# A change to a kernel

A Trainium2 kernel in raw Bass for eight cores. Each change is traced through the code before it is run; then its result is given, and at the end why.

## The inputs

From the reference program:

~~~python
kernel_name = 'mk_prb_d1_jaxref_1024_a71427'
def setup_inputs(seed: int = 0):
    np.random.seed(seed)
    _w = jnp.asarray
    def _L0_attn_setup():
        import jax, jax.numpy as jnp
        import numpy as np
        H = 1024
        NH = 16
        HD = H // NH
        key = jax.random.key(seed)
        ks = jax.random.split(key, 9)
        s = 0.02
        return {'hidden_states': jax.random.normal(ks[0], (2, 2048, H), dtype=jnp.float32), 'Wq': jax.random.normal(ks[1], (H, H), dtype=jnp.float32) * s, 'bq': jnp.zeros((H,), dtype=jnp.float32), 'Wk': jax.random.normal(ks[2], (H, H), dtype=jnp.float32) * s, 'bk': jnp.zeros((H,), dtype=jnp.float32), 'Wv': jax.random.normal(ks[3], (H, H), dtype=jnp.float32) * s, 'bv': jnp.zeros((H,), dtype=jnp.float32), 'Wo': jax.random.normal(ks[4], (H, H), dtype=jnp.float32) * s, 'bo': jnp.zeros((H,), dtype=jnp.float32)}
    _L0_attn_in = _L0_attn_setup()
    def _L0_ffn_setup():
        import jax, jax.numpy as jnp
        import numpy as np
        B, N, D = (4, 2048, 1024)
        SPARSITY = 0.01
        key = jax.random.key(seed)
        k1, k2, k3 = jax.random.split(key, 3)
        x = jax.random.normal(k1, (B, N, D), dtype=jnp.float32)
        spatial = jax.random.normal(k2, (D, D), dtype=jnp.float32) * 0.02
        freq = jnp.fft.fft(spatial, axis=-1)
        k = int(D * SPARSITY)
        mag = jnp.abs(freq)
        kth = jax.lax.top_k(mag, k)[0][:, -1:]
        w_sparse = jnp.where(mag >= kth, freq, 0.0 + 0j)
        bias = jax.random.normal(k3, (D,), dtype=jnp.float32) * 0.01
        return {'x': x, 'w_freq_real': jnp.real(w_sparse).astype(jnp.float32), 'w_freq_imag': jnp.imag(w_sparse).astype(jnp.float32), 'bias': bias}
    _L0_ffn_in = _L0_ffn_setup()
    _d = {
        "L0_attn_hidden_states": _L0_attn_in["hidden_states"],
        "L0_attn_Wq": _L0_attn_in["Wq"],
        "L0_attn_bq": _L0_attn_in["bq"],
        "L0_attn_Wk": _L0_attn_in["Wk"],
        "L0_attn_bk": _L0_attn_in["bk"],
        "L0_attn_Wv": _L0_attn_in["Wv"],
        "L0_attn_bv": _L0_attn_in["bv"],
        "L0_attn_Wo": _L0_attn_in["Wo"],
        "L0_attn_bo": _L0_attn_in["bo"],
        "L0_ffn_w_freq_real": _L0_ffn_in["w_freq_real"],
        "L0_ffn_w_freq_imag": _L0_ffn_in["w_freq_imag"],
        "L0_ffn_bias": _L0_ffn_in["bias"],
    }
    _x0 = _d["L0_attn_hidden_states"]
    _d["L0_attn_hidden_states"] = jax.random.normal(jax.random.fold_in(jax.random.key(seed), 1), (8, 4096, 1024), dtype=_x0.dtype)
    del _x0
    return _d
~~~

## The kernel

This version passes the check below.

~~~python
import contextlib
import numpy as np
import concourse.bass as bass
import concourse.mybir as mybir
from concourse.bass_utils import run_bass_kernel_spmd
F32 = mybir.dt.float32
F16 = mybir.dt.float16
AF = mybir.ActivationFunctionType
ALU = mybir.AluOpType
T = 4096
D = 1024
NPAIR = 8
NG = 64
NST = 16
NSTEP = NG * NST
NTT = T // 128
NP = 5
LN64 = float(np.log(64.0))
SLOTS_A_STEP = 2.65
CREDIT_MAX = 3.5
CHORE_A_STEP = 0.6
NXH = 7
AHEAD = 5
FIRST_F = 20
EARLY_Q = (56, 57, 58, 59)
def pair_of(g):
    return g // 8
def d1_kinds(cp):
    return [("D1", cp + 2 * c, a) for a in range(8) for c in range(2)]
def d2_kinds(r):
    return [("D2", r, b, pp) for b in range(2) for pp in range(2)]
class Plan:
    def __init__(self):
        self.jobs = []
        self.head = []
        self.slots = []
        self.done = []
        self.chores = []
        self.chore_ord = {}
        self.z_at = {}
        self.tail = []
        self.fil_ord = {}
        self.con_ord = {}
        self.where = {}
        self.bank = {}
        self.before = {}
        self.last_bank = 1
        self.holder = [None, None]
        self._build()
    @staticmethod
    def n_slots(kind):
        return {"V": 16, "F": 9, "D1": 4, "D2": 8, "O1": 6, "O2": 2}.get(kind[0], 8)
    @staticmethod
    def cost(kind):
        return 0.5 if kind[0] in ("V", "D2") else 1.0
    def _begin(self, kind):
        self.jobs.append(kind)
        j = len(self.jobs) - 1
        self.where[kind] = j
        self.bank[j] = 1 - self.last_bank
        if kind[0] != "Z":
            self.last_bank = self.bank[j]
        self.before[j] = self.holder[self.bank[j]]
        self.holder[self.bank[j]] = j
        return j
    def _end(self, j):
        if self.jobs[j][0] != "Z":
            self.fil_ord[j] = len(self.fil_ord)
        self.con_ord[j] = len(self.con_ord)
    def _build(self):
        for b in range(8):
            here = []
            for kind in ([("K", 0, b)] + ([("Q", b)] if b < 2 else [])
                         + [("V", 0, 2 * b), ("V", 0, 2 * b + 1)]):
                j = self._begin(kind)
                self._end(j)
                here.append(j)
            self.head.append(here)
        todo = []
        dft = []
        for cp in range(2):
            todo += [("U", cp, a, i) for a in range(8) for i in range(6 if cp else 4)]
            dft += d1_kinds(cp)
            for c in range(2):
                todo += [("W", cp + 2 * c, i) for i in range(10)]
                dft += d2_kinds(cp + 2 * c)
        back = dft + [("V", 1, b) for b in range(16)]
        back += [("F", r) for r in range(FIRST_F)]
        back += [("V", 2, b) for b in range(16)]
        back += [("F", r) for r in range(FIRST_F, 64)]
        back += [("V", 3, b) for b in range(16)]
        first = []
        ended_at, chore_at = {}, {}
        now, at, credit, time = None, 0, 0.0, 0.0
        def job_ready(kind, s):
            if kind[0] == "D1":
                cp = kind[1] % 2
                return chore_at.get(("U", cp, kind[2], 5 if cp else 3), s) < s - 2
            if kind[0] == "D2":
                return chore_at.get(("W", kind[1], 9), s) < s - 3
            if kind[0] == "Q" and kind[1] in EARLY_Q:
                return ended_at.get(("V", 3, 15), s) < s
            return True
        def chore_ready(c, s):
            if c[0] == "U":
                if c[2] >= 2:
                    need = [("D1", c[1], c[2] - 2), ("D1", c[1] + 2, c[2] - 2)]
                else:
                    need = d1_kinds(0)[-4:] if c[1] else []
                n = 8 * c[1] + c[2]
                if n >= 9 and ended_at.get(("D2", 2, 1, 1), s) > s - 4:
                    return False
                if n >= 2 and chore_at.get(("U", *divmod(n - 2, 8), 1), s) > s - 4:
                    return False
            else:
                need = d1_kinds(c[1] % 2)
                if c[1] >= 2:
                    need = need + d2_kinds(c[1] - 2)
                elif c[1] == 1:
                    need = need + d2_kinds(2)
            return all(ended_at.get(k, s) < s for k in need)
        for s in range(NSTEP):
            g, d = divmod(s, NST)
            p, qs = divmod(g, 8)
            if d == 0:
                if g == 48:
                    first += [("K", 7, 0), ("K", 7, 1)] + [("Q", i) for i in EARLY_Q]
                    back += [("O1", i) for i in range(64)]
                if g + 2 < NG and g + 2 not in EARLY_Q:
                    first.append(("Q", g + 2))
                if p < 6 or (p == 6 and qs >= 2):
                    first.append(("K", p + 1, qs))
            if p == 7 and qs >= 1 and d == 4:
                back = [("O2", 8 * (qs - 1) + i) for i in range(8)] + back
            if s >= NST - 1:
                credit = min(credit + SLOTS_A_STEP, CREDIT_MAX)
                time = min(time + CHORE_A_STEP, 1.5)
            mine = []
            while todo and chore_ready(todo[0], s) and time > 0.0:
                c = todo.pop(0)
                time -= 0.7 if c[0] == "W" and c[2] < 6 else 0.42
                chore_at[c] = s
                self.chore_ord[c] = len(self.chore_ord)
                mine.append(c)
            self.chores.append(mine)
            here, ended = [], []
            while now is not None or first or back:
                if now is None:
                    pick = next((q for q in (first, back) if q and job_ready(q[0], s)), None)
                    if pick is None:
                        break
                    now, at = self._begin(pick.pop(0)), 0
                kind = self.jobs[now]
                if credit < self.cost(kind):
                    break
                credit -= self.cost(kind)
                here.append((now, at))
                at += 1
                if at == self.n_slots(kind):
                    self._end(now)
                    ended.append(now)
                    ended_at[kind] = s
                    now = None
            self.slots.append(here)
            self.done.append(ended)
            if d == 0 and g >= 1:
                self.z_at[s] = self._begin(("Z", g - 1))
                self._end(self.z_at[s])
        assert not todo
        assert now is None or self.jobs[now][0][0] == "O"
        self.open_at_end = (now, at)
        self.z_last = self._begin(("Z", NG - 1))
        self._end(self.z_last)
        if now is not None:
            self._end(now)
            self.tail.append(now)
        for kind in back + [("O2", 56 + i) for i in range(8)]:
            j = self._begin(kind)
            self._end(j)
            self.tail.append(j)
        self.ended_at = ended_at
        self.rows = [k for k in self.jobs if k[0] in ("F", "O1", "O2")]
        self.row_of = {k: n for n, k in enumerate(self.rows)}
        assert len(self.rows) == 192
        for r in range(64):
            assert self.row_of[("F", r)] + NXH <= self.row_of[("O1", r)]
            assert self.row_of[("O1", r)] + NXH <= self.row_of[("O2", r)]
        for g in range(2, NG):
            assert ended_at[("Q", g)] < NST * g - 2
        for p in range(1, 8):
            assert ended_at[("K", p, 7)] < 8 * NST * p - 2
        for v in range(1, 4):
            for i in range(16):
                assert ended_at[("V", v, i)] < 16 * NST * v + i - 2
def build_nc():
    plan = Plan()
    jobs = plan.jobs
    nc = bass.Bass("TRN2", target_bir_lowering=False, dynamic_dma_scratch_size=8192)
    x_d = nc.dram_tensor("x", [T, D], F32, kind="ExternalInput").ap()
    wq_d = nc.dram_tensor("wq", [128, 8, 1024], F32, kind="ExternalInput").ap()
    wk_d = nc.dram_tensor("wk", [128, 8, 1024], F32, kind="ExternalInput").ap()
    wv_d = nc.dram_tensor("wv", [128, 4, 2048], F32, kind="ExternalInput").ap()
    wo_d = nc.dram_tensor("wo", [128, 8, 1024], F32, kind="ExternalInput").ap()
    bqk_d = nc.dram_tensor("bqkT", [128, 16], F32, kind="ExternalInput").ap()
    bo_d = nc.dram_tensor("bo_row", [1, D], F32, kind="ExternalInput").ap()
    fb_d = nc.dram_tensor("fb_row", [1, D], F32, kind="ExternalInput").ap()
    bv_d = nc.dram_tensor("bv_row", [4, 512], F32, kind="ExternalInput").ap()
    wr_d = nc.dram_tensor("wr", [128, 8, 1024], F32, kind="ExternalInput").ap()
    wi_d = nc.dram_tensor("wi", [128, 8, 1024], F32, kind="ExternalInput").ap()
    tw_d = nc.dram_tensor("twid", [128, 6144], F16, kind="ExternalInput").ap()
    ident_d = nc.dram_tensor("ident", [128, 128], F16, kind="ExternalInput").ap()
    eb_d = nc.dram_tensor("eb", [128, 128], F16, kind="ExternalInput").ap()
    one_d = nc.dram_tensor("ones", [128, 64], F16, kind="ExternalInput").ap()
    out_d = nc.dram_tensor("out", [T, D], F32, kind="ExternalOutput").ap()
    part_d = nc.dram_tensor("part_scr", [64, 128, 512], F32, kind="Internal").ap()
    def sb(name, cols, dt=F16):
        return nc.alloc_sbuf_tensor(name, [128, cols], dt).ap()
    XNT = sb("xnt", 8 * T)
    SL = sb("slots", 9 * 4096)
    KB = sb("kbuf", 2 * 4096)
    QB = sb("qbuf", 3 * 512)
    PB = sb("pbuf", NP * 2048)
    PSB = sb("psum_p", 2 * 2048)
    WKB = sb("wkb", 2 * 1024)
    WQB = sb("wqb", 2 * 1024)
    WVB = sb("wvb", 2048)
    XH = sb("xh", NXH * 512, F32)
    RT = sb("rt", 512, F32)
    R16 = sb("r16", 16, F32)
    BVB = sb("bvb", 512)
    BZ = sb("bz", 1024)
    EB = sb("ebt", 128)
    ID = sb("identt", 128)
    ONE = sb("onest", 64)
    BQK = sb("bqkt", 16, F32)
    ST = sb("st", 2 * 12, F32)
    MV = sb("mv", 8 * 2, F32)
    LNV = sb("lnv", 8, F32)
    RSTD = sb("rstd", 8, F32)
    EPSB = sb("epsb", 1, F32)
    def slot(i):
        return SL[:, i * 4096:(i + 1) * 4096]
    def ot(p):
        return slot(8 if p == 0 else p - 1)
    def pbuf(s):
        return PB[:, (s % NP) * 2048:(s % NP + 1) * 2048]
    def psb(g):
        return PSB[:, (g % 2) * 2048:(g % 2 + 1) * 2048]
    def qbuf(g):
        if g in EARLY_Q:
            return WVB[:, (g - EARLY_Q[0]) * 512:(g - EARLY_Q[0] + 1) * 512]
        return QB[:, (g % 3) * 512:(g % 3 + 1) * 512]
    def kbuf(p):
        return KB[:, (p % 2) * 4096:(p % 2 + 1) * 4096]
    def xh(n):
        return XH[:, (n % NXH) * 512:(n % NXH + 1) * 512]
    MM = SL[:, 6 * 4096:8 * 4096]
    GB = SL[:, 2 * 4096:4 * 4096]
    TMP = SL[:, 4 * 4096:4 * 4096 + 2048]
    TW = SL[:, 4 * 4096 + 2048:6 * 4096]
    WB = [WVB, TMP]
    xh16 = XH.bitcast(F16)
    EO = [xh16[:, i * 512:(i + 1) * 512] for i in range(2)]
    UB = xh16[:, 1024:3072]
    x_a = SL[:, 2 * 4096:5 * 4096].bitcast(F32)
    XT = [x_a[:, i * 1024:(i + 1) * 1024] for i in range(6)]
    XN = [SL[:, 5 * 4096 + i * 1024:5 * 4096 + (i + 1) * 1024] for i in range(4)]
    def ub(c, a):
        return UB[:, ((a % 2) * 2 + c) * 512:((a % 2) * 2 + c + 1) * 512]
    def tw(r, cc):
        return TW[:, (2 * r + cc) * 768:(2 * r + cc + 1) * 768]
    def gq(c, q):
        return GB[:, c * 4096 + q * 1024:c * 4096 + (q + 1) * 1024]
    def vq(c, rho):
        return {0: gq(c, 0), 1: TMP[:, 0:1024], 2: gq(c, 1), 3: TMP[:, 1024:2048]}[rho]
    def part(ap, m):
        return ap.rearrange("p (c m k) -> p m c k", c=2, m=2)[:, m]
    ps = [nc.alloc_psum_tensor(f"pS{i}", [128, 1024], F32).ap() for i in range(2)]
    po = [nc.alloc_psum_tensor(f"pO{i}", [128, 512], F32).ap() for i in range(2)]
    pf = [nc.alloc_psum_tensor(f"pF{i}", [128, 512], F32).ap() for i in range(2)]
    ptr = po[1].bitcast(F16)
    with contextlib.ExitStack() as stack:
        def sem(name):
            return stack.enter_context(nc.semaphore(name))
        s_con = sem("consts_in")
        s_tw = sem("twiddles_in")
        s_x = [sem(f"x_in{i}") for i in range(6)]
        s_w = [sem(f"wf_in{i}") for i in range(2)]
        s_wk = [sem(f"wk_in{i}") for i in range(2)]
        s_wq = [sem(f"wq_in{i}") for i in range(2)]
        s_wv = sem("wv_in")
        s_wo = sem("wo_in")
        s_hl = [sem(f"half_in{i}") for i in range(NXH)]
        s_hs = [sem(f"half_out{i}") for i in range(NXH)]
        s_ms = sem("memsets")
        s_st = sem("stats")
        s_rs = sem("rstd")
        s_xn = sem("xn")
        s_tp = sem("transposed")
        s_xt = sem("xnt")
        s_dft = sem("dft_sums")
        s_id = sem("identity_in")
        s_bz = sem("bias_rows_in")
        s_sc = sem("scores")
        s_ex = sem("exps")
        s_pv = sem("pv")
        s_add = sem("adds")
        s_z = sem("sums")
        s_nrm = sem("norm")
        s_fil = sem("filler")
        s_con2 = sem("consumed")
        blk = stack.enter_context(nc.Block())
        def adds_at(s):
            g, d = divmod(s, NST)
            return g * (NST - 1) + max(d, 1)
        @blk.tensor
        def _(te):
            def transposes(t):
                te.wait_ge(s_xn, t + 1)
                if t >= 1:
                    te.wait_ge(s_xt, t)
                for j in range(8):
                    at = 512 * (j % 2) + j // 2
                    last = te.transpose(ptr[:, j * 128:(j + 1) * 128],
                                        XN[t % 4][:, at:at + 509:4], ID)
                last.then_inc(s_tp, 1)
            def filler(j, i):
                kind = jobs[j]
                b = pf[plan.bank[j]]
                if i == 0 and plan.before[j] is not None:
                    te.wait_ge(s_con2, plan.con_ord[plan.before[j]] + 1)
                end = i == plan.n_slots(kind) - 1
                if kind[0] == "K":
                    p, tb = kind[1:]
                    if i == 0 and tb == 0:
                        te.wait_ge(s_wk[p % 2], (p // 2 + 1) * 16)
                    w = WKB[:, (p % 2) * 1024 + i * 128:(p % 2) * 1024 + (i + 1) * 128]
                    mm = te.matmul(b, w, XNT[:, i * T + tb * 512:i * T + (tb + 1) * 512],
                                   start=(i == 0), stop=end)
                elif kind[0] == "Q":
                    p, tb = divmod(kind[1], 8)
                    if i == 0 and tb == 0:
                        te.wait_ge(s_wq[p % 2], (p // 2 + 1) * 16)
                    w = WQB[:, (p % 2) * 1024 + i * 128:(p % 2) * 1024 + (i + 1) * 128]
                    mm = te.matmul(b, w, XNT[:, i * T + tb * 512:i * T + (tb + 1) * 512],
                                   start=(i == 0), stop=end)
                elif kind[0] == "V":
                    v, tt = kind[1:]
                    if i == 0 and tt == 0:
                        te.wait_ge(s_wv, (v + 1) * 48)
                    t, k = 2 * tt + i // 8, i % 8
                    mm = te.matmul(b[:, (i // 8) * 256:(i // 8 + 1) * 256],
                                   XNT[:, k * T + t * 128:k * T + (t + 1) * 128],
                                   WVB[:, k * 256:(k + 1) * 256],
                                   start=(k == 0), stop=(k == 7), skip_group_check=True)
                elif kind[0] == "F":
                    t, h = divmod(kind[1], 2)
                    if i == 0 and kind[1] == 0:
                        te.wait_ge(s_con2, plan.con_ord[plan.where[("D2", 3, 1, 1)]] + 1)
                    if i < 8:
                        mm = te.matmul(b, XNT[:, i * T + t * 128:i * T + (t + 1) * 128],
                                       MM[:, i * 1024 + h * 512:i * 1024 + (h + 1) * 512],
                                       start=(i == 0), stop=False)
                    else:
                        mm = te.matmul(b, EB, BZ[:, h * 512:(h + 1) * 512], start=False, stop=True)
                elif kind[0] == "D1":
                    r, a = kind[1:]
                    m, cc = divmod(i, 2)
                    if i == 0:
                        te.wait_ge(s_tw, 16)
                        te.wait_ge(s_dft, plan.chore_ord[("U", r % 2, a, 5 if r % 2 else 3)] + 1)
                    u = ub(r // 2, a)
                    mm = te.matmul(b, u[:, (2 * m + cc) * 128:(2 * m + cc + 1) * 128],
                                   tw(r, cc)[:, m * 256:m * 256 + 512], start=(i == 0), stop=end)
                elif kind[0] == "D2":
                    r, nb, pp = kind[1:]
                    h, i2 = divmod(i, 4)
                    m, cc = divmod(i2, 2)
                    if i == 0:
                        te.wait_ge(s_dft, plan.chore_ord[("W", r, 9)] + 1)
                    v = vq(r // 2, 2 * pp + h)
                    col = cc * 512 + m * 256 + nb * 128
                    mm = te.matmul(b[:, h * 256:(h + 1) * 256], v[:, col:col + 128],
                                   tw(2 * pp + h, cc)[:, m * 256:(m + 1) * 256],
                                   start=(i2 == 0), stop=(i2 == 3), skip_group_check=True)
                else:
                    t, h = divmod(kind[1], 2)
                    first, count = (0, 6) if kind[0] == "O1" else (6, 2)
                    if i == 0:
                        te.wait_ge(s_wo, 16)
                        te.wait_ge(s_nrm, 3 * 48 if kind[0] == "O1" else 3 * (57 + t // 4))
                    c = first + i
                    mm = te.matmul(b, ot(c)[:, t * 128:(t + 1) * 128],
                                   XNT[:, c * T + h * 512:c * T + (h + 1) * 512],
                                   start=(i == 0), stop=end)
                if end:
                    mm.then_inc(s_fil, 1)
            def scores(u):
                g, kc = divmod(u, 32)
                p = pair_of(g)
                if kc == 0:
                    te.wait_ge(s_con2, plan.con_ord[plan.where[("Q", g)]] + 1)
                    if g % 8 == 0 and g > 0:
                        te.wait_ge(s_con2, plan.con_ord[plan.where[("K", p, 7)]] + 1)
                if g == 0 and kc % 4 == 0:
                    te.wait_ge(s_con2, plan.con_ord[plan.where[("K", 0, kc // 4)]] + 1)
                if u >= 2:
                    te.wait_ge(s_ex, u - 1)
                k, q, b = kbuf(p), qbuf(g), ps[u % 2]
                te.matmul(b[:, 0:512], k[0:64, kc * 128:(kc + 1) * 128], q[0:64, :],
                          start=True, stop=True)
                te.matmul(b[:, 512:1024], k[64:128, kc * 128:(kc + 1) * 128], q[64:128, :],
                          start=True, stop=True, tile_position=(64, 0)).then_inc(s_sc, 1)
            def values(u):
                g, kc = divmod(u, 32)
                p = pair_of(g)
                if kc == 0:
                    if g >= 2:
                        te.wait_ge(s_nrm, 3 * (g - 1))
                    if g == 1:
                        te.wait_ge(s_xt, NTT)
                if g % 16 == 0 and kc % 2 == 0:
                    te.wait_ge(s_con2, plan.con_ord[plan.where[("V", p // 2, kc // 2)]] + 1)
                v, b = slot(p)[:, kc * 128:(kc + 1) * 128], po[g % 2]
                e = pbuf(u // 2)[:, (u % 2) * 1024:(u % 2 + 1) * 1024]
                te.matmul(b[0:64, :], v[:, 0:64], e[:, 0:512], start=(kc == 0), stop=(kc == 31),
                          skip_group_check=True)
                mm = te.matmul(b[64:128, :], v[:, 64:128], e[:, 512:1024], start=(kc == 0),
                               stop=(kc == 31), tile_position=(0, 64), skip_group_check=True)
                if u % 2 == 1:
                    mm.then_inc(s_pv, 1)
            def sums(j):
                g = jobs[j][1]
                b, e = pf[plan.bank[j]], psb(g)
                te.wait_ge(s_con2, plan.con_ord[plan.before[j]] + 1)
                te.wait_ge(s_add, adds_at(NST * g + NST - 1))
                te.matmul(b[0:64, :], ONE, e[:, 0:512], start=True, stop=False, skip_group_check=True)
                te.matmul(b[64:128, :], ONE, e[:, 512:1024], start=True, stop=False,
                          tile_position=(0, 64), skip_group_check=True)
                te.matmul(b[0:64, :], ONE, e[:, 1024:1536], start=False, stop=True,
                          skip_group_check=True)
                te.matmul(b[64:128, :], ONE, e[:, 1536:2048], start=False, stop=True,
                          tile_position=(0, 64), skip_group_check=True).then_inc(s_z, 1)
            def step(s):
                if s + 1 < NSTEP:
                    scores(2 * s + 2)
                for j, i in plan.slots[s]:
                    filler(j, i)
                if s + 1 < NSTEP:
                    scores(2 * s + 3)
                elif s >= 0:
                    te.wait_ge(s_ex, 2 * NSTEP)
                if s >= 0:
                    values(2 * s)
                    values(2 * s + 1)
                if s in plan.z_at:
                    sums(plan.z_at[s])
            te.wait_ge(s_id, 16)
            for t in range(4):
                transposes(t)
            te.wait_ge(s_con, 3 * 16)
            te.wait_ge(s_bz, 2 * 16)
            for b in range(8):
                te.wait_ge(s_xt, 4 * b + 4)
                for j in plan.head[b]:
                    for i in range(plan.n_slots(jobs[j])):
                        filler(j, i)
                if b == 0:
                    scores(0)
                    scores(1)
                else:
                    step(2 * b - 1)
                if b < 7:
                    transposes(4 * b + 4)
                step(2 * b)
                if b < 7:
                    for t in range(4 * b + 5, 4 * b + 8):
                        transposes(t)
            for s in range(15, NSTEP):
                step(s)
            now, at = plan.open_at_end
            sums(plan.z_last)
            for j in plan.tail:
                for i in range(at if j == now else 0, plan.n_slots(jobs[j])):
                    filler(j, i)
        @blk.scalar
        def _(sc):
            sc.dma_start(out=ID, in_=ident_d).then_inc(s_id, 16)
            sc.dma_start(out=EB, in_=eb_d).then_inc(s_con, 16)
            sc.dma_start(out=ONE, in_=one_d).then_inc(s_con, 16)
            sc.dma_start(out=BQK, in_=bqk_d).then_inc(s_con, 16)
            def rstd(t):
                c = t % 8
                sc.wait_ge(s_st, 3 * (t + 1))
                sc.activation(LNV[:, c:c + 1], MV[:, 2 * c + 1:2 * c + 2], AF.Ln,
                              bias=EPSB).then_inc(s_rs, 1)
                sc.wait_ge(s_rs, 2 * t + 1)
                if t >= 8:
                    sc.wait_ge(s_xn, t - 7)
                sc.activation(RSTD[:, c:c + 1], LNV[:, c:c + 1], AF.Exp,
                              scale=-0.5).then_inc(s_rs, 1)
            def exps(u):
                s = u // 2
                if u % 2 == 0 and s >= NP:
                    sc.wait_ge(s_pv, s - NP + 1)
                    sc.wait_ge(s_add, adds_at(s - NP))
                sc.wait_ge(s_sc, u + 1)
                sc.activation(pbuf(s)[:, (u % 2) * 1024:(u % 2 + 1) * 1024], ps[u % 2], AF.Exp,
                              bias=-LN64, scale=0.125).then_inc(s_ex, 1)
            sc.wait_ge(s_ms, 2)
            rstd(0)
            rstd(1)
            for t in range(NTT):
                if t + 2 < NTT:
                    rstd(t + 2)
                sc.wait_ge(s_tp, t + 1)
                sc.activation(XNT.rearrange("p (j t) -> p j t", j=8)[:, :, t * 128:(t + 1) * 128],
                              ptr.rearrange("p (j t) -> p j t", j=8),
                              AF.Copy).then_inc(s_xt, 1)
                if t % 4 == 3:
                    exps(t - 3)
                    exps(t - 2)
                elif t % 4 == 0 and t >= 4:
                    exps(t - 2)
                    exps(t - 1)
            for u in range(30, 2 * NSTEP):
                exps(u)
        @blk.vector
        def _(v):
            v.memset(BZ, 0.0).then_inc(s_ms, 1)
            v.memset(EPSB, 1e-5).then_inc(s_ms, 1)
            def stats(t):
                x, c = XT[t % 6], t % 8
                v.wait_ge(s_x[t % 6], (t // 6 + 1) * 16)
                o = ST[:, (t % 2) * 12:(t % 2 + 1) * 12]
                v.bn_stats(o[:, 0:6], x[:, 0:512]).then_inc(s_st, 1)
                v.bn_stats(o[:, 6:12], x[:, 512:1024]).then_inc(s_st, 1)
                v.wait_ge(s_st, 3 * t + 2)
                if t >= 8:
                    v.wait_ge(s_xn, t - 7)
                v.bn_aggr(MV[:, 2 * c:2 * c + 2], o).then_inc(s_st, 1)
            def consume(j):
                kind, b = jobs[j], pf[plan.bank[j]]
                v.wait_ge(s_fil, plan.fil_ord[j] + 1)
                if kind[0] == "K":
                    p, tb = kind[1:]
                    op = v.tensor_scalar(kbuf(p)[:, tb * 512:(tb + 1) * 512], b,
                                         BQK[:, 8 + p:9 + p], None, ALU.add)
                elif kind[0] == "Q":
                    p = kind[1] // 8
                    op = v.tensor_scalar(qbuf(kind[1]), b, BQK[:, p:p + 1], None, ALU.add)
                elif kind[0] == "V":
                    g2, tt = kind[1:]
                    dst = SL[:, 2 * g2 * 4096:(2 * g2 + 2) * 4096].rearrange(
                        "p (r k c) -> p k r c", r=2, k=32)[:, 2 * tt:2 * tt + 2]
                    op = v.tensor_tensor(dst, b.rearrange("p (k r c) -> p k r c", k=2, r=2),
                                         BVB.rearrange("p (k r c) -> p k r c", k=2, r=2), ALU.add)
                elif kind[0] == "D1":
                    r, a = kind[1:]
                    q, cc = divmod(a, 2)
                    op = v.tensor_copy(gq(r // 2, q)[:, cc * 512:(cc + 1) * 512], b)
                elif kind[0] == "D2":
                    r, nb, pp = kind[1:]
                    jm = 2 * r + nb
                    dst = MM[:, jm * 1024:(jm + 1) * 1024].rearrange(
                        "p (k r) -> p r k", r=4)[:, 2 * pp:2 * pp + 2]
                    op = v.tensor_scalar_mul(dst, b.rearrange("p (r k) -> p r k", r=2), 1.0 / D)
                else:
                    n = plan.row_of[kind]
                    v.wait_ge(s_hl[n % NXH], (n // NXH + 1) * 16)
                    op = v.tensor_tensor(xh(n), b, xh(n), ALU.add)
                op.then_inc(s_con2, 1)
            def chore(c):
                n = plan.chore_ord[c]
                if n >= 1:
                    v.wait_ge(s_dft, n)
                if c[0] == "U":
                    cp, a, i = c[1:]
                    n = 8 * cp + a
                    ws = WB[n % 2].rearrange("p (m q c) -> p m q c", m=2, q=4)
                    if i == 0:
                        v.wait_ge(s_w[n % 2], 32 * (n // 2 + 1))
                    if i < 2:
                        if i == 0 and (cp or a >= 2):
                            prev = ("D1", cp + 2, a - 2) if a >= 2 else ("D1", 2, 6 + a)
                            v.wait_ge(s_fil, plan.fil_ord[plan.where[prev]] + 1)
                        op = v.tensor_tensor(EO[i].rearrange("p (m c) -> p m c", m=2),
                                             ws[:, :, i], ws[:, :, i + 2],
                                             ALU.subtract if cp else ALU.add)
                    elif cp == 0:
                        op = v.tensor_tensor(ub(i - 2, a), EO[0], EO[1],
                                             ALU.subtract if i == 3 else ALU.add)
                    else:
                        k, m = divmod(i - 2, 2)
                        op = v.tensor_tensor(ub(k, a)[:, m * 256:(m + 1) * 256],
                                             EO[0][:, m * 256:(m + 1) * 256],
                                             EO[1][:, (1 - m) * 256:(2 - m) * 256],
                                             ALU.add if k == m else ALU.subtract)
                else:
                    r, i = c[1:]
                    k = r // 2
                    t0, t1 = TMP[:, 0:1024], TMP[:, 1024:2048]
                    if i == 0 and r:
                        prev = ("D2", {2: 0, 1: 2, 3: 1}[r], 1, 1)
                        v.wait_ge(s_fil, plan.fil_ord[plan.where[prev]] + 1)
                    if i == 0:
                        v.wait_ge(s_con2, plan.con_ord[plan.where[("D1", r % 2 + 2, 7)]] + 1)
                    if i < 4:
                        lo, hi = gq(k, i // 2), gq(k, i // 2 + 2)
                        op = v.tensor_tensor(hi if i % 2 else (t1 if i else t0), lo, hi,
                                             ALU.subtract if i % 2 else ALU.add)
                    elif i < 6:
                        op = v.tensor_tensor(gq(k, i - 4), t0, t1,
                                             ALU.subtract if i == 5 else ALU.add)
                    else:
                        w, m = divmod(i - 6, 2)
                        op = v.tensor_tensor(part((t1 if w else t0), m), part(gq(k, 2), m),
                                             part(gq(k, 3), 1 - m),
                                             ALU.add if w == m else ALU.subtract)
                op.then_inc(s_dft, 1)
            def norm(j):
                g = jobs[j][1]
                p, qs = divmod(g, 8)
                v.wait_ge(s_z, g + 1)
                v.transpose(RT, pf[plan.bank[j]]).then_inc(s_con2, 1)
                v.wait_ge(s_con2, plan.con_ord[j] + 1)
                v.reciprocal(R16, RT[:, 0:512:32]).then_inc(s_nrm, 1)
                v.wait_ge(s_nrm, 3 * g + 1)
                v.transpose(RT.rearrange("p (b c) -> p b c", c=32),
                            R16.unsqueeze(2).to_broadcast([128, 16, 32])).then_inc(s_nrm, 1)
                v.wait_ge(s_nrm, 3 * g + 2)
                v.wait_ge(s_pv, NST * (g + 1))
                v.tensor_tensor(ot(p)[:, qs * 512:(qs + 1) * 512], po[g % 2], RT,
                                ALU.mult).then_inc(s_nrm, 1)
            def add(s):
                g, d = divmod(s, NST)
                if d == 1:
                    v.wait_ge(s_ex, 2 * s + 2)
                    if g >= 2:
                        v.wait_ge(s_z, g - 1)
                    v.tensor_tensor(psb(g), pbuf(s - 1), pbuf(s), ALU.add).then_inc(s_add, 1)
                elif d > 1:
                    v.wait_ge(s_ex, 2 * s + 2)
                    v.wait_ge(s_add, adds_at(s) - 1)
                    v.tensor_tensor(psb(g), psb(g), pbuf(s), ALU.add).then_inc(s_add, 1)
            def normed(t):
                c = t % 8
                v.wait_ge(s_rs, 2 * t + 2)
                if t >= 4:
                    v.wait_ge(s_tp, t - 3)
                v.tensor_scalar(XN[t % 4], XT[t % 6], MV[:, 2 * c:2 * c + 1], RSTD[:, c:c + 1],
                                ALU.subtract, ALU.mult).then_inc(s_xn, 1)
            def first_jobs(b):
                if b == 0:
                    v.wait_ge(s_con, 3 * 16)
                    v.wait_ge(s_wv, 48)
                for j in plan.head[b]:
                    consume(j)
            stats(0)
            stats(1)
            for t in range(NTT):
                b, k = divmod(t, 4)
                if t + 2 < NTT:
                    stats(t + 2)
                normed(t)
                if b and k == 1:
                    first_jobs(b - 1)
                if b and k == 3:
                    add(2 * b - 2)
                if b >= 2 and k == 0:
                    add(2 * b - 3)
            first_jobs(7)
            add(13)
            add(14)
            for s in range(15, NSTEP):
                add(s)
                for j in plan.done[s]:
                    if jobs[j][0] == "V" and jobs[j][2] == 0:
                        v.wait_ge(s_wv, (jobs[j][1] + 1) * 48)
                    consume(j)
                for c in plan.chores[s]:
                    chore(c)
                if s in plan.z_at:
                    norm(plan.z_at[s])
            norm(plan.z_last)
            for j in plan.tail:
                consume(j)
        @blk.sync
        def _(sp):
            for t in range(NTT):
                if t >= 6:
                    sp.wait_ge(s_xn, t - 5)
                sp.dma_start(out=XT[t % 6], in_=x_d[t * 128:(t + 1) * 128, :]).then_inc(s_x[t % 6], 16)
            sp.wait_ge(s_tp, NTT)
            sp.dma_start(out=TW, in_=tw_d).then_inc(s_tw, 16)
            def tile(d, r):
                return d[(r // 2) * 128:(r // 2 + 1) * 128, (r % 2) * 512:(r % 2 + 1) * 512]
            def load(n):
                kind, r = plan.rows[n]
                if n >= NXH:
                    sp.wait_ge(s_hs[n % NXH], (n // NXH) * 16)
                sp.dma_start(out=xh(n), in_=tile(x_d, r) if kind == "F" else part_d[r]
                             ).then_inc(s_hl[n % NXH], 16)
            sp.wait_ge(s_fil, plan.fil_ord[plan.where[("D1", 3, 7)]] + 1)
            for n in range(AHEAD):
                load(n)
            for n in range(192):
                if n + AHEAD < 192:
                    load(n + AHEAD)
                kind, r = plan.rows[n]
                sp.wait_ge(s_con2, plan.con_ord[plan.where[(kind, r)]] + 1)
                sp.dma_start(out=tile(out_d, r) if kind == "O2" else part_d[r], in_=xh(n)
                             ).then_inc(s_hs[n % NXH], 16)
            for b in range(NXH):
                sp.wait_ge(s_hs[b], len(range(b, 192, NXH)) * 16)
        @blk.gpsimd
        def _(gp):
            def fil(kind):
                return plan.fil_ord[plan.where[kind]] + 1
            def load_wf(n):
                w = WB[n % 2]
                if n == 0:
                    gp.wait_ge(s_fil, fil(("V", 0, 15)))
                elif n == 1:
                    gp.wait_ge(s_tp, NTT)
                elif n == 9:
                    gp.wait_ge(s_fil, fil(("D2", 2, 1, 1)))
                if n >= 2:
                    cp, a = divmod(n - 2, 8)
                    gp.wait_ge(s_dft, plan.chore_ord[("U", cp, a, 1)] + 1)
                gp.dma_start(out=w[:, 0:1024], in_=wr_d[:, n % 8, :]).then_inc(s_w[n % 2], 16)
                gp.dma_start(out=w[:, 1024:2048], in_=wi_d[:, n % 8, :]).then_inc(s_w[n % 2], 16)
            def load_wk(p):
                if p >= 2:
                    gp.wait_ge(s_fil, fil(("K", p - 2, 7)))
                gp.dma_start(out=WKB[:, (p % 2) * 1024:(p % 2 + 1) * 1024],
                             in_=wk_d[:, p, :]).then_inc(s_wk[p % 2], 16)
            def load_wq(p):
                if p >= 2:
                    gp.wait_ge(s_fil, fil(("Q", 8 * (p - 2) + 7)))
                gp.dma_start(out=WQB[:, (p % 2) * 1024:(p % 2 + 1) * 1024],
                             in_=wq_d[:, p, :]).then_inc(s_wq[p % 2], 16)
            def load_wv(j):
                if j >= 1:
                    gp.wait_ge(s_fil, fil(("V", j - 1, 15)))
                    gp.wait_ge(s_con2, plan.con_ord[plan.where[("V", j - 1, 15)]] + 1)
                if j == 1:
                    gp.wait_ge(s_dft, plan.chore_ord[("U", 1, 7, 1)] + 1)
                gp.dma_start(out=WVB, in_=wv_d[:, j, :]).then_inc(s_wv, 16)
                for i in range(2):
                    gp.dma_start(out=BVB[:, i * 256:(i + 1) * 256],
                                 in_=bv_d[j:j + 1, i * 256:(i + 1) * 256].partition_broadcast(128)
                                 ).then_inc(s_wv, 16)
            load_wk(0)
            load_wq(0)
            load_wv(0)
            gp.wait_ge(s_ms, 1)
            gp.dma_start(out=BZ[0:1, :], in_=bo_d).then_inc(s_bz, 16)
            gp.dma_start(out=BZ[1:2, :], in_=fb_d).then_inc(s_bz, 16)
            load_wk(1)
            load_wq(1)
            load_wk(2)
            for n in range(16):
                load_wf(n)
            load_wv(1)
            for p in range(7):
                if 3 <= p + 2 < 8:
                    load_wk(p + 2)
                if p + 1 >= 2:
                    load_wq(p + 1)
                if p in (1, 3):
                    load_wv((p + 3) // 2)
            gp.wait_ge(s_fil, max(fil(("Q", 57)), fil(("V", 3, 15)), fil(("K", 7, 1)), fil(("F", 63))))
            gp.dma_start(out=XNT.rearrange("p (j t) -> p j t", j=8)[:, :, 0:1024],
                         in_=wo_d).then_inc(s_wo, 16)
    return nc
def _host_constants():
    m = np.arange(256, dtype=np.float64)
    tw = np.zeros((4, 2, 128, 768), np.float64)
    for r in range(4):
        for cc in range(2):
            dd = np.arange(128, dtype=np.float64) + 128 * cc
            ang = 2.0 * np.pi * np.outer(dd, 4 * m + r) / D
            tw[r, cc] = np.concatenate([np.cos(ang), np.sin(ang), -np.cos(ang)], axis=1)
    eb = np.zeros((128, 128), np.float16)
    eb[0:2, :] = 1.0
    return {"twid": np.ascontiguousarray(
                tw.astype(np.float32).astype(np.float16).transpose(2, 0, 1, 3).reshape(128, 6144)),
            "ident": np.eye(128, dtype=np.float16), "eb": eb,
            "ones": np.ones((128, 64), np.float16)}
def kernel(L0_attn_hidden_states, L0_attn_Wq, L0_attn_bq, L0_attn_Wk,
           L0_attn_bk, L0_attn_Wv, L0_attn_bv, L0_attn_Wo, L0_attn_bo,
           L0_ffn_w_freq_real, L0_ffn_w_freq_imag, L0_ffn_bias):
    f = np.float32
    x = np.ascontiguousarray(np.asarray(L0_attn_hidden_states, f))
    j, q = np.divmod(np.arange(D), 128)
    feature = 4 * ((j % 2) * 128 + q) + j // 2
    def by_column(w, n):
        return np.ascontiguousarray(
            np.asarray(w, f).T[feature].reshape(8, 128, n, D // n).transpose(1, 2, 0, 3).reshape(128, n, 8 * D // n))
    bqkT = np.ascontiguousarray(np.concatenate(
        [np.asarray(L0_attn_bq, f).reshape(8, 128).T,
         np.asarray(L0_attn_bk, f).reshape(8, 128).T], axis=1))
    bv = np.asarray(L0_attn_bv, f).reshape(4, 1, 256)
    shared = {
        "wq": by_column(L0_attn_Wq, 8), "wk": by_column(L0_attn_Wk, 8),
        "wv": by_column(L0_attn_Wv, 4),
        "wo": np.ascontiguousarray(np.asarray(L0_attn_Wo, f).T.reshape(8, 128, D).transpose(1, 0, 2)),
        "bqkT": bqkT,
        "bo_row": np.asarray(L0_attn_bo, f).reshape(1, D),
        "fb_row": np.asarray(L0_ffn_bias, f).reshape(1, D),
        "bv_row": np.ascontiguousarray(np.broadcast_to(bv, (4, 2, 256)).reshape(4, 512)),
        "wr": np.ascontiguousarray(np.asarray(L0_ffn_w_freq_real, f)
                                   .reshape(8, 128, 8, 128).transpose(1, 2, 0, 3).reshape(128, 8, 1024)),
        "wi": np.ascontiguousarray(np.asarray(L0_ffn_w_freq_imag, f)
                                   .reshape(8, 128, 8, 128).transpose(1, 2, 0, 3).reshape(128, 8, 1024)),
        **_host_constants(),
    }
    in_maps = []
    for b in range(8):
        m = dict(shared)
        m["x"] = np.ascontiguousarray(x[b])
        in_maps.append(m)
    nc = build_nc()
    res = run_bass_kernel_spmd(nc, in_maps, core_ids=list(range(8)))
    out = np.stack([res.results[b]["out"] for b in range(8)], axis=0)
    return out.astype(np.float32)
~~~

## The check

Each version is built for the chip and then run in the instruction-level simulator with its race detector on. The run must end, and the outputs must be finite and agree with the reference within bounds. A version can fail by a data race, a semaphore race, a deadlock, NaN or inf, wrong values, a read of memory that it has not written, or a refusal by the build. The simulator fills memory that was never written with NaN and refuses most reads of bytes that still belong to an earlier tile.

## Change 1, to the kernel above

~~~diff
--- before.py
+++ after.py
@@ -19,6 +19,8 @@
 SLOTS_A_STEP = 2.65
 CREDIT_MAX = 3.5
 CHORE_A_STEP = 0.6
+POOL_A_STEP = 1.9
+ON_POOL = (0, 2, 4, 6, 8, 10, 12, 14)
 NXH = 7
 AHEAD = 5
 FIRST_F = 20
@@ -37,6 +39,7 @@
         self.done = []
         self.chores = []
         self.chore_ord = {}
+        self.pool_ord = {}
         self.z_at = {}
         self.tail = []
         self.fil_ord = {}
@@ -76,10 +79,12 @@
                 self._end(j)
                 here.append(j)
             self.head.append(here)
-        todo = []
+        todo, todo_pool = [], []
         dft = []
         for cp in range(2):
-            todo += [("U", cp, a, i) for a in range(8) for i in range(6 if cp else 4)]
+            for a in range(8):
+                mine = todo_pool if 8 * cp + a in ON_POOL else todo
+                mine += [("U", cp, a, i) for i in range(6 if cp else 4)]
             dft += d1_kinds(cp)
             for c in range(2):
                 todo += [("W", cp + 2 * c, i) for i in range(10)]
@@ -91,13 +96,16 @@
         back += [("V", 3, b) for b in range(16)]
         first = []
         ended_at, chore_at = {}, {}
-        now, at, credit, time = None, 0, 0.0, 0.0
+        now, at, credit, time, pool_time = None, 0, 0.0, 0.0, 0.0
         def job_ready(kind, s):
             if kind[0] == "D1":
                 cp = kind[1] % 2
                 return chore_at.get(("U", cp, kind[2], 5 if cp else 3), s) < s - 2
             if kind[0] == "D2":
                 return chore_at.get(("W", kind[1], 9), s) < s - 3
+            if kind[0] == "O1":
+                need = [("Q", i) for i in EARLY_Q] + [("V", 3, 15), ("K", 7, 1), ("F", 63)]
+                return all(ended_at.get(k, s) < s for k in need)
             if kind[0] == "Q" and kind[1] in EARLY_Q:
                 return ended_at.get(("V", 3, 15), s) < s
             return True
@@ -135,6 +143,12 @@
             if s >= NST - 1:
                 credit = min(credit + SLOTS_A_STEP, CREDIT_MAX)
                 time = min(time + CHORE_A_STEP, 1.5)
+                pool_time = min(pool_time + POOL_A_STEP, 2.0)
+            while todo_pool and chore_ready(todo_pool[0], s) and pool_time > 0.0:
+                c = todo_pool.pop(0)
+                pool_time -= 1.2 if c[1] and c[3] >= 2 else 2.2
+                chore_at[c] = s
+                self.pool_ord[c] = len(self.pool_ord)
             mine = []
             while todo and chore_ready(todo[0], s) and time > 0.0:
                 c = todo.pop(0)
@@ -166,7 +180,7 @@
             if d == 0 and g >= 1:
                 self.z_at[s] = self._begin(("Z", g - 1))
                 self._end(self.z_at[s])
-        assert not todo
+        assert not todo and not todo_pool
         assert now is None or self.jobs[now][0][0] == "O"
         self.open_at_end = (now, at)
         self.z_last = self._begin(("Z", NG - 1))
@@ -261,6 +275,7 @@
     WB = [WVB, TMP]
     xh16 = XH.bitcast(F16)
     EO = [xh16[:, i * 512:(i + 1) * 512] for i in range(2)]
+    EOP = [xh16[:, 3072 + i * 512:3072 + (i + 1) * 512] for i in range(2)]
     UB = xh16[:, 1024:3072]
     x_a = SL[:, 2 * 4096:5 * 4096].bitcast(F32)
     XT = [x_a[:, i * 1024:(i + 1) * 1024] for i in range(6)]
@@ -299,6 +314,7 @@
         s_tp = sem("transposed")
         s_xt = sem("xnt")
         s_dft = sem("dft_sums")
+        s_dfp = sem("dft_sums_pool")
         s_id = sem("identity_in")
         s_bz = sem("bias_rows_in")
         s_sc = sem("scores")
@@ -310,6 +326,12 @@
         s_fil = sem("filler")
         s_con2 = sem("consumed")
         blk = stack.enter_context(nc.Block())
+        def wait_first_sum(eng, cp, a, i):
+            c = ("U", cp, a, i)
+            if c in plan.pool_ord:
+                eng.wait_ge(s_dfp, plan.pool_ord[c] + 1)
+            else:
+                eng.wait_ge(s_dft, plan.chore_ord[c] + 1)
         def adds_at(s):
             g, d = divmod(s, NST)
             return g * (NST - 1) + max(d, 1)
@@ -368,7 +390,7 @@
                     m, cc = divmod(i, 2)
                     if i == 0:
                         te.wait_ge(s_tw, 16)
-                        te.wait_ge(s_dft, plan.chore_ord[("U", r % 2, a, 5 if r % 2 else 3)] + 1)
+                        wait_first_sum(te, r % 2, a, 5 if r % 2 else 3)
                     u = ub(r // 2, a)
                     mm = te.matmul(b, u[:, (2 * m + cc) * 128:(2 * m + cc + 1) * 128],
                                    tw(r, cc)[:, m * 256:m * 256 + 512], start=(i == 0), stop=end)
@@ -727,7 +749,7 @@
                     gp.wait_ge(s_fil, fil(("D2", 2, 1, 1)))
                 if n >= 2:
                     cp, a = divmod(n - 2, 8)
-                    gp.wait_ge(s_dft, plan.chore_ord[("U", cp, a, 1)] + 1)
+                    wait_first_sum(gp, cp, a, 1)
                 gp.dma_start(out=w[:, 0:1024], in_=wr_d[:, n % 8, :]).then_inc(s_w[n % 2], 16)
                 gp.dma_start(out=w[:, 1024:2048], in_=wi_d[:, n % 8, :]).then_inc(s_w[n % 2], 16)
             def load_wk(p):
@@ -745,12 +767,37 @@
                     gp.wait_ge(s_fil, fil(("V", j - 1, 15)))
                     gp.wait_ge(s_con2, plan.con_ord[plan.where[("V", j - 1, 15)]] + 1)
                 if j == 1:
-                    gp.wait_ge(s_dft, plan.chore_ord[("U", 1, 7, 1)] + 1)
+                    wait_first_sum(gp, 1, 7, 1)
                 gp.dma_start(out=WVB, in_=wv_d[:, j, :]).then_inc(s_wv, 16)
                 for i in range(2):
                     gp.dma_start(out=BVB[:, i * 256:(i + 1) * 256],
                                  in_=bv_d[j:j + 1, i * 256:(i + 1) * 256].partition_broadcast(128)
                                  ).then_inc(s_wv, 16)
+            def first_sums(cp, a, i):
+                n = plan.pool_ord[("U", cp, a, i)]
+                if n >= 1:
+                    gp.wait_ge(s_dfp, n)
+                n = 8 * cp + a
+                ws = WB[n % 2].rearrange("p (m q c) -> p m q c", m=2, q=4)
+                if i == 0:
+                    gp.wait_ge(s_w[n % 2], 32 * (n // 2 + 1))
+                if i < 2:
+                    if i == 0 and (cp or a >= 2):
+                        prev = ("D1", cp + 2, a - 2) if a >= 2 else ("D1", 2, 6 + a)
+                        gp.wait_ge(s_fil, plan.fil_ord[plan.where[prev]] + 1)
+                    op = gp.tensor_tensor(EOP[i].rearrange("p (m c) -> p m c", m=2),
+                                         ws[:, :, i], ws[:, :, i + 2],
+                                         ALU.subtract if cp else ALU.add)
+                elif cp == 0:
+                    op = gp.tensor_tensor(ub(i - 2, a), EOP[0], EOP[1],
+                                         ALU.subtract if i == 3 else ALU.add)
+                else:
+                    k, m = divmod(i - 2, 2)
+                    op = gp.tensor_tensor(ub(k, a)[:, m * 256:(m + 1) * 256],
+                                         EOP[0][:, m * 256:(m + 1) * 256],
+                                         EOP[1][:, (1 - m) * 256:(2 - m) * 256],
+                                         ALU.add if k == m else ALU.subtract)
+                op.then_inc(s_dfp, 1)
             load_wk(0)
             load_wq(0)
             load_wv(0)
@@ -760,8 +807,18 @@
             load_wk(1)
             load_wq(1)
             load_wk(2)
+            load_wf(0)
+            load_wf(1)
             for n in range(16):
-                load_wf(n)
+                cp, a = divmod(n, 8)
+                if n in ON_POOL:
+                    first_sums(cp, a, 0)
+                    first_sums(cp, a, 1)
+                if n + 2 < 16:
+                    load_wf(n + 2)
+                if n in ON_POOL:
+                    for i in range(2, 6 if cp else 4):
+                        first_sums(cp, a, i)
             load_wv(1)
             for p in range(7):
                 if 3 <= p + 2 < 8:
~~~

### Trace

1. The hunks in order.
   - Constants `POOL_A_STEP` and `ON_POOL` (even n from 0 to 14).
   - `Plan.pool_ord`; `todo` split into `todo` (odd n and all W) and `todo_pool` (even n).
   - `job_ready` gains an O1 clause; a pool budget and loop are added; the final assert covers both lists.
   - `EOP`: f16 columns 3072..4095 of XH.
   - Semaphore `s_dfp`; helper `wait_first_sum`, used in D1, `load_wf` and `load_wv(1)`.
   - `first_sums` on the Pool queue; `load_wf(n)` interleaved as 0, 1, then n+2 inside the loop.

2. The plan lists. `mine = todo_pool if 8 * cp + a in ON_POOL else todo` followed by `mine +=` extends the chosen list in place, so nothing is lost. Even n gives 4 entries for cp 0 and 6 for cp 1: 4·4 + 4·6 = 40 in `pool_ord`. They are numbered in list order, which is n = 0, 2, ..., 14 with i rising. The Pool program issues i = 0, 1, then `range(2, 6 if cp else 4)` in the same n order. So the value `pool_ord + 1` on `s_dfp` matches the issue order one to one. `chore_ord` stays dense over the odd n and W, and the vector engine follows `plan.chores` in that order.

3. Is EOP free memory? XH has 7·512 fp32 = 7168 f16 columns. EO is 0..1023, UB is 1024..3071 and EOP is 3072..4095, which is exactly `xh(3)`. The only other writers are SP's `load` calls, the first behind `sp.wait_ge(s_fil, ... ("D1", 3, 7) ...)`. TensorE issues D1(1,6) before D1(3,7) and waits there for `pool_ord[("U",1,6,5)] + 1 = 40`. All Pool accesses to EOP have finished by then. No overlap in time.

4. Operand legality on Pool. All operands are SBUF f16: WVB (filled by a casting DMA from gpsimd), EOP and UB. None is PSUM, which the Trainium skill forbids for GpSimd. Shapes: EOP[i] as `[p, 2, 256]` against `ws[:, :, i]` with 2048/(2·4) = 256, equal. For cp = 1, slices of 256 columns on both sides. Add and subtract are ordinary `tensor_tensor` operations. Legal.

5. Same-engine order on Pool. The skill's GPSIMD page warns that consecutive Pool instructions do not synchronise the cores. Each `first_sums` begins with `gp.wait_ge(s_dfp, n)`, where n counts all earlier pool sums. EOP[0], EOP[1] are therefore complete before i = 2, and i = 0 of the next set cannot overwrite them early. Closed.

6. WVB hand-over. Even n use `WB[0] = WVB`.
   - n = 0: `load_wf(0)` waits for V(0,15) on `s_fil`; `first_sums(0,0,0)` waits `s_w[0] >= 32`.
   - n = 2's data: `load_wf(2)` in iteration 0 waits `pool_ord[U(0,0,1)] + 1 = 2`. Both reads of WVB are i = 0 and 1, so they are done.
   - n = 14: its load comes in iteration 12 after U(1,4,1); the sum waits `s_w[0] >= 32·8 = 256`, which is 8 loads of 32.
   No two loads on one semaphore are in flight together: load n+2 follows a sum that waited for the full count of load n. No mixing of increments.

7. `load_wv(1)` writes WVB but now waits U(1,7,1), a vector sum over TMP. Is WVB still being read by U(1,6,1) on Pool? Before that DMA, Pool issued `first_sums(1,6,5)`, which waited `s_dfp >= 39`, past U(1,6,0) and U(1,6,1). The reads are complete before the DMA is issued.

8. TMP. Odd loads wait through the `s_dft` branch on the vector sum n-2. `load_wf(9)` also waits D2(2,1,1), so TMP's use as `vq` for r = 0 and 2 is over. The W chores remain on the vector engine after the odd U sums of their half, whose `s_w[1]` waits cover the loads.

9. UB. Even a writes half 0 from Pool, odd a writes half 1 from the vector engine. Pool waits `prev`: a >= 2 gives D1(cp+2, a-2), the last reader of that half; cp = 1, a = 0 gives D1(2,6), which read half 0. The reader side is `wait_first_sum(te, r % 2, a, 5 or 3)`: even a resolves to `s_dfp`, odd to `s_dft`. Both directions are ordered. For n = 0 there is no earlier UB contents to protect.

10. Can the in-order Pool queue form a cycle? Before first_sums(n), iteration n-1 issues `load_wf(n+1)`, which waits for vector U(n-1,1); except for n = 8, the plan does not require that before U(n).
    - n = 2: Pool waits for vector U(0,1,1). D1(0,2) needs Pool, but TensorE places D1(0,1) ahead of it, and that was only planned after U(0,1,3). The vector sum is thus scheduled earlier.
    - Vector U(0,5,0) needs `load_wf(5)` in iteration 3, behind first_sums of n = 2, which needs D1(2,0). The plan made U(0,5,0) need D1(2,3), later still. No cycle.
    - n = 8: Pool stops at `load_wf(9)` until D2(2,1,1), although the plan may place U(1,0) earlier. D1(1,0) follows D2(2,1,1) in `dft`, so TensorE reaches D2 first. D2(2,1,1) itself needs only n up to 7 from the sums. No cycle.
    - n = 14: waits D1(3,4), which needs U(1,4,5), already issued.

11. Weight loads behind the Pool loop. `load_wk(0..2)` and `load_wq(0..1)` precede it. The first one behind it is `load_wq(2)`, needed by Q(16), which the plan adds at g = 14, step 224. It needs U(1,7,1) on the vector engine. Rough schedule: a pool set takes about 4 steps (2.2 against 1.9 a step), plus 3 of delay and about 3 for its D1 pair, so about 10 steps for two sets; cp 0 ends near step 60, W and D2 for r = 0, 2 near 100, cp 1's D1 near 150. U(1,7,1) is then about 145, ahead of 224. The load then passes `fil(("Q", 7))`, long done.

12. Do the asserts hold? `ended_at[("V", 1, i)] < 256 + i - 2` depends on the DFT ending near 190 by the estimate; V then has about 128 slot costs against about 1.65 a step left over from Q and K, 78 steps, ending close to 268. That is tight on paper, but the estimate is coarse. The vector-only schedule had nearly the same chain (two sets of 2.8 to 4.2 steps plus the same delays), and the vector list is now shorter, so W is not later. An assertion failure cannot be excluded by hand, though nothing shows one.

13. O1's new clause asks for EARLY_Q, V(3,15), K(7,1) and F(63) to have ended, exactly those of the `s_wo` load's wait. O1 cannot then stand ahead of a job that the load needs. When O1 is not ready and `first` has no ready job at its head, `pick` is None and the step goes on; unplaced O jobs go to the tail, and the row asserts check the distances.

14. Forecast. The riskiest new access is the Pool write of UB against D1's reads, closed by `gp.wait_ge(s_fil, plan.fil_ord[plan.where[prev]] + 1)` and the `s_dfp` branch of `wait_first_sum`. EOP is closed by SP's D1(3,7) wait, and the queue order has no cycle. The residual risk is an assert in the plan. The version is expected to pass.

Verdict before the run: it passes the check (chance of passing: 85 in 100).

### Result

The version passed the check. It also gave the right result on a Trainium2 chip.

## Why change 1 passed

A near version deadlocked:

~~~text
DeadlockException: Deadlock detected!
simulate(): machine quiescent with 5 timeline(s) still parked — deadlock:
  Core 0: PL waits for PE, PE waits for PL.
  Core 0: PL is stuck at I-27743 (EventSemaphore, just before kernel.py:828): filler (Sem146) is 284 and must be >= 287. PE I-11741 (Matmult, kernel.py:412) would add 1, but comes 29 instructions after I-11712, where PE is stuck; 147 more instructions would add to it.
  Core 0: PE is stuck at I-11712 (EventSemaphore, just before kernel.py:412): wo_in (Sem115) is 0 and must be >= 16. PL I-27744 (DMACopy, kernel.py:828) would add 16, but comes 1 instruction after I-27743, where PL is stuck.
[cut]
~~~

From that version to this one:

~~~diff
--- before.py
+++ after.py
@@ -104,4 +104,7 @@
             if kind[0] == "D2":
                 return chore_at.get(("W", kind[1], 9), s) < s - 3
+            if kind[0] == "O1":
+                need = [("Q", i) for i in EARLY_Q] + [("V", 3, 15), ("K", 7, 1), ("F", 63)]
+                return all(ended_at.get(k, s) < s for k in need)
             if kind[0] == "Q" and kind[1] in EARLY_Q:
                 return ended_at.get(("V", 3, 15), s) < s
~~~

The easiest place to break is the plan's order around the `wo` load. Pool waits on `s_fil` for `max(fil(("Q", 57)), fil(("V", 3, 15)), fil(("K", 7, 1)), fil(("F", 63)))` before it overwrites columns of XNT. TensorE waits `te.wait_ge(s_wo, 16)` at an O1 job. TensorE executes its jobs in plan order, so an O1 placed ahead of any job in that max closes a cycle. This rule comes from the code.

F, V(3) and O1 share the ordered list `back`, and K(7,0), K(7,1) lead `first`. Q(56) behind them is ready only when `ended_at.get(("V", 3, 15), s) < s`. In the step that ends V(3,15), Q(56) is still barred. If K(7,1) is already done, O1 is then ready without the new clause, and the loop begins it before it tests `credit`.

The near version's message fits: 64 V, 64 F, 32 D1, 16 D2, 58 K and Q(0) to Q(49) make 284. One O1, then Q(56) and Q(57), make 287, the value Pool lacks, while PE waits for `wo_in`. The message prints no job names, but only an O1 or O2 job waits for `wo_in`, and the order of the two lists gives the rest.

The clause makes O1 wait until Q(56) to Q(59), V(3,15), K(7,1) and F(63) have ended in an earlier step. The kernel before the change had no such line; only its schedule protected it.

The trace in hindsight. Step 13 decided it: O1 "cannot then stand ahead of a job that the load needs".

False steps:
- Step 3, "The only other writers are SP's `load` calls": `consume` also writes `xh(n)` on the vector engine, after those loads, so the overlap conclusion stands.
- Step 11, "The first one behind it is `load_wq(2)`": `load_wv(1)` comes first, then `load_wk(3)`, then `load_wq(2)`.
- Step 12, "so W is not later": this does not follow. W needs every D1 job of its half, and half of those wait for Pool's sums, so a shorter vector list does not show it. That O1 came ahead of Q(56) in the near version, and not in the kernel before, suggests that the schedule did move later.
- Step 13, "exactly those of the `s_wo` load's wait": the clause also names Q(56), Q(58) and Q(59), a superset.

Step 14 ranked UB above this order. Steps 11 and 12 rested on estimated step counts; the build settles the asserts, and the finished run settles the queue order.

To carry over. When a change shifts a planner's timing, check that each job waiting on a late load can only be placed after every job that load waits for, including in the very step where a strict "ended before this step" test still bars one of them.
